# A change to a kernel

A Trainium2 kernel in raw Bass. Each change is traced through the code before it is run; then its result is given, and at the end why.

## The inputs

From the reference program:

~~~python
kernel_name = 'mk_seq_postln_d1_jaxref_r4_234f24'
~~~

The reference program's inputs, by name, type and shape:

~~~text
L0_attn_x: float32 [8, 512, 256]
L0_attn_Wq: float32 [256, 256]
L0_attn_Wk: float32 [256, 256]
L0_attn_Wv: float32 [256, 512]
L0_attn_Wg: float32 [256, 512]
L0_attn_Wo: float32 [512, 256]
L0_attn_gn_weight: float32 [128]
L0_ffn_w_gate: int32 [768, 256]
L0_ffn_w_up: int32 [768, 256]
L0_ffn_w_down: int32 [256, 768]
~~~

## The kernel

This version passes the check below. Parts that the changes do not touch are left out, as marked.

~~~python
from contextlib import ExitStack
import numpy as np
import concourse.bass as bass
from concourse import mybir
F32 = mybir.dt.float32
F32R = mybir.dt.float32r
I32 = mybir.dt.int32
ALU = mybir.AluOpType
ACT = mybir.ActivationFunctionType
P = 128
D = 256
KD = D // P
H = 4
DK = 64
DV = 128
V = H * DV
HID = 768
HB = HID // P
SEQ = 512
TS = SEQ // P
EPS = 1e-5
ROPE_BASE = 10000.0
SCALE = float(np.float32(1.0 / 127.0))
X1T_LAG, DOWN_LAG = 3, 6
FFN_LAG = 4
def rope_tables():
    f32 = np.float32
    inv_freq = (f32(1.0) / np.power(f32(ROPE_BASE), np.arange(0, DK, 2, dtype=f32) / f32(DK))).astype(f32)
    angle = np.outer(np.arange(SEQ, dtype=f32), inv_freq).astype(f32)
    cos, sin = np.cos(angle).astype(np.float64), np.sin(angle).astype(np.float64)
    gamma = 1.0 - np.exp2(-5.0 - np.arange(H))
    steps = np.arange(SEQ) - SEQ // 2
    decay = np.stack([gamma ** steps[:, None] * DK ** -0.5, gamma ** -steps[:, None]], 1)
    wave = np.stack([np.stack([cos, cos], 1), np.stack([-sin, sin], 1)], 1)
    full = decay[:, None, :, :, None, None] * wave[:, :, None, None]
    full = full.reshape(TS, P, 2, 2 * H * DK).transpose(1, 0, 2, 3)
    return np.ascontiguousarray(full.astype(f32))
def build_block(nc, xT, x, w_proj, w_o, gn, w_ffn, rope, out):
    tokens = x.shape[0]
    NT = tokens // P
    NSEQ = NT // TS
    LAST = NT + DOWN_LAG + 1
    FIRST_LOOP = 2
    with ExitStack() as ctx:
        def sb(name, shape, dt=F32):
            return ctx.enter_context(nc.sbuf_tensor(name, shape, dt))
        def bank(name):
            return ctx.enter_context(nc.psum_tensor(name, [P, 512], F32))
        def sem(name):
            return ctx.enter_context(nc.semaphore(name))
# ... lines 51 to 56 left out
        NF = KD * 2 * HID + HB * D
        wf_int = sb("wf_int", [P, NF], I32)
        wp_raw = wf_int[:, 0:3 * KD * 512].bitcast(F32).rearrange("p (c k n) -> p c k n", c=3, k=KD)
        wf_hi = sb("wf_hi", [P, NF], F32R)
        wf_lo = sb("wf_lo", [P, NF], F32R)
# ... lines 62 to 70 left out
        def ffn_part(c):
            return slice(c * NF // 3, (c + 1) * NF // 3)
        def gate_up(w, k, kind, hb):
            at = (k * 2 + kind) * HID + hb * P
            return w[:, at:at + P]
        def down_w(w, hb):
            at = KD * 2 * HID + hb * D
            return w[:, at:at + D]
        xT_raw = sb("xT_raw", [P, 2, KD, 2 * P])
        xT_hi = sb("xT_hi", [P, 2, KD, 2 * P], F32R)
        xT_lo = sb("xT_lo", [P, 2, KD, 2 * P], F32R)
        x_sb = sb("x_sb", [P, 4, D])
        rot_c = sb("rot_c", [P, 512])
        rot_s = sb("rot_s", [P, 512])
        qk = sb("qk", [P, 2, 512])
        kT = sb("kT", [P, 2, 2, P])
        qT = sb("qT", [P, 2, 2, 2, P])
        v_sb = sb("v_sb", [P, 2, V])
        g_sb = sb("g_sb", [P, 2, V])
        attn = sb("attn", [P, 2, H, P])
        state = sb("state", [P, 2, DV])
        sq = sb("sq", [P, P])
        ms = sb("ms", [P, 2, H])
        ms_eps = sb("ms_eps", [P, 2, H])
        rms = sb("rms", [P, 2, H])
        y = sb("y", [P, V])
        yT_hi = sb("yT_hi", [P, V], F32R)
        yT_lo = sb("yT_lo", [P, V], F32R)
        z1 = sb("z1", [P, D])
        st1 = sb("st1", [P, 6])
        mv1 = sb("mv1", [P, 2])
        ve1 = sb("ve1", [P, 1])
        rs1 = sb("rs1", [P, 1])
        x1 = sb("x1", [P, 4, D])
        x1_late = sb("x1_late", [P, 4, D])
        x1T_hi = sb("x1T_hi", [P, 2, KD, 2 * P], F32R)
        x1T_lo = sb("x1T_lo", [P, 2, KD, 2 * P], F32R)
        act_g = sb("act_g", [P, 2, 2 * P])
        h_full = sb("h_full", [P, 2, 2 * P])
        h_hi = sb("h_hi", [P, 2, HB, 2 * P], F32R)
        h_lo = sb("h_lo", [P, 2, HB, 2 * P], F32R)
        z2 = sb("z2", [P, D])
        st2 = sb("st2", [P, 6])
        mv2 = sb("mv2", [P, 2])
        ve2 = sb("ve2", [P, 1])
        rs2 = sb("rs2", [P, 1])
        x2 = sb("x2", [P, 2, D])
        b_rows = [bank("b_rows0"), bank("b_rows1")]
        b_turn = bank("b_turn")
        b_score = bank("b_score")
        b_o = bank("b_o")
        b_state = bank("b_state")
        b_ffn = [bank("b_ffn0"), bank("b_ffn1")]
        wp_in = [sem(f"wp_in{c}") for c in range(3 * KD)]
        wo_in, gn_in = sem("wo_in"), sem("gn_in")
        wf_in = [sem(f"wf_in{c}") for c in range(3)]
        rope_in = [sem(f"rope_in{t}") for t in range(TS)]
        xT_in = [sem(f"xT_in{r}") for r in range(2)]
        x_in = [sem(f"x_in{r}") for r in range(2)]
        consts = sem("consts")
        wp_high, wp_split = sem("wp_high"), sem("wp_split")
        wo_scaled, wo_high, wo_split = sem("wo_scaled"), sem("wo_high"), sem("wo_split")
        filled, wf_high, wf_split = sem("filled"), sem("wf_high"), sem("wf_split")
        wide_counted, wide_summed, wide_known = sem("wide_counted"), sem("wide_summed"), sem("wide_known")
        xT_high, xT_split = sem("xT_high"), sem("xT_split")
        qk_done, v_done, g_done = sem("qk_done"), sem("v_done"), sem("g_done")
        rot_parts, rotated = sem("rot_parts"), sem("rotated")
        qkT_done, qkT_copied = sem("qkT_done"), sem("qkT_copied")
        v_copied, g_gated = sem("v_copied"), sem("g_gated")
        scores_done, masked = sem("scores_done"), sem("masked")
        o_done, state_done, state_copied = sem("o_done"), sem("state_done"), sem("state_copied")
        squared, ms_ready, rms_ready, y_ready = sem("squared"), sem("ms_ready"), sem("rms_ready"), sem("y_ready")
        yT_done, yT_high, yT_split = sem("yT_done"), sem("yT_high"), sem("yT_split")
        wo_done, z1_ready, z1_stats, z1_moments = sem("wo_done"), sem("z1_ready"), sem("z1_stats"), sem("z1_moments")
        z1_var, z1_rstd, x1_ready = sem("z1_var"), sem("z1_rstd"), sem("x1_ready")
        x1T_done, x1T_high, x1T_split = sem("x1T_done"), sem("x1T_high"), sem("x1T_split")
        x1_kept = sem("x1_kept")
        ffn_done = [sem(f"ffn_done{j}") for j in range(3)]
        silu_done = [sem(f"silu_done{j}") for j in range(3)]
        h_ready = [sem(f"h_ready{j}") for j in range(3)]
# ... lines 151 to 155 left out
        def exists(n, lo=0):
            return not isinstance(n, int) or lo <= n < NT
        def is_slot(s, n):
            return isinstance(s, int) and s == n
        def ffn_slot(s):
            return not isinstance(s, int) or FFN_LAG <= s < NT + FFN_LAG
        def states_to(q, t):
            return 3 * q + min(t + 1, TS - 1)
        def row_bank(t, k):
            return b_rows[(5 * t + k) % 2]
        def walk(eng, slot):
            for s in range(FIRST_LOOP * TS):
                slot(s, s // TS, s % TS)
            with eng.Fori(FIRST_LOOP, NSEQ) as q:
                for t in range(TS):
                    slot(TS * q + t, q, t)
            for s in range(NT, LAST):
                slot(s, s // TS, s % TS)
        def walk_to_last(eng, slot):
            for s in range(FIRST_LOOP * TS):
                slot(s, s // TS, s % TS, s + 2 < NT)
            with eng.Fori(FIRST_LOOP, NSEQ - 1) as q:
                for t in range(TS):
                    slot(TS * q + t, q, t, True)
            for s in range(TS * (NSEQ - 1), LAST):
                slot(s, s // TS, s % TS, s + 2 < NT)
        def back(q, t, lag):
            d = t - lag
            return q + d // TS, d % TS
        block = ctx.enter_context(nc.Block())
        @block.sync
        def _(sp):
            def load_xT(pair, ring):
                sp.dma_start(xT_raw[:, ring], xT[:, :, bass.ds(pair * 2 * P, 2 * P)]).then_inc(xT_in[ring], 16)
            def load_x(pair, ring):
                rows = x[bass.ds(pair * 2 * P, 2 * P), :].rearrange("(a p) d -> p a d", p=P)
                sp.dma_start(x_sb[:, 2 * ring:2 * ring + 2, :], rows).then_inc(x_in[ring], 16)
            def load_w_proj(c):
                for k in range(KD):
                    sp.dma_start(wp_raw[:, c, k], w_proj[:, c, k]).then_inc(wp_in[KD * c + k], 16)
# ... lines 196 to 206 left out
            for c in range(3):
                if c == 1:
                    sp.dma_start(rope_sb[:, 2], rope[:, 2]).then_inc(rope_in[2], 16)
                sp.dma_start(wf_int[:, ffn_part(c)], w_ffn[:, ffn_part(c)]).then_inc(wf_in[c], 16)
            sp.dma_start(rope_sb[:, 3], rope[:, 3]).then_inc(rope_in[3], 16)
            load_x(1, 1)
            def slot(s, q, t):
# ... lines 214 to 225 left out
                if exists(n):
                    tn = back(q, t, DOWN_LAG + 1)[1]
                    sp.wait_ge(x2_ready, n + 1)
                    sp.dma_start(out[bass.ds(n * P, P), :], x2[:, tn % 2, :]).then_inc(stored[tn % 2], 16)
            for s in range(0, FIRST_LOOP * TS):
                slot(s, s // TS, s % TS)
# ... lines 232 to 239 left out
        def _(pe):
            def wait_bank(s, k, stages):
                n, banks = len(stages), 2 if len(stages) == len(row_stages) else 1
                for d in range(banks, 6 * n, banks):
                    back_slots, stage = divmod(k - d, n)
                    lag, read = stages[stage]
                    m = s + back_slots - lag
                    if exists(m):
                        pe.wait_ge(read, m + 1)
                        return
            row_stages = [(0, rot_parts), (0, v_copied), (0, g_gated), (2, z1_ready), (DOWN_LAG, z2_ready)]
            turn_stages = [(1, qkT_copied), (X1T_LAG, x1T_split), (2, yT_split)]
            def split_product(dst, stat, mov, begun=False, more=False):
                n = len(stat)
                for i in range(n):
                    (sh, sl), (mh, ml) = stat[i], mov[i]
                    passes = [(sh, mh), (sh, ml), (sl, mh)]
                    passes = [p for p in passes if p[0] is not None and p[1] is not None]
                    for j, (a, b) in enumerate(passes):
                        mm = pe.matmul(dst, a, b, start=(i == 0 and j == 0 and not begun),
                                       stop=(i == n - 1 and j == len(passes) - 1 and not more))
                return mm
            def turn_qk(s, q, t):
                n, tn = s - 1, back(q, t, 1)[1]
                if exists(n):
                    pe.wait_ge(rotated, n + 1)
                    wait_bank(s, 0, turn_stages)
                    for b in range(4):
                        mm = pe.transpose(b_turn[:, b * P:(b + 1) * P], qk[:, tn % 2, b * P:(b + 1) * P], ident[:])
                    mm.then_inc(qkT_done, 1)
            def project(s, q, t, c, done):
                if not exists(s):
                    return
                ring, at = (t // 2) % 2, (t % 2) * P
                stat = [(xT_hi[:, ring, k, at:at + P], xT_lo[:, ring, k, at:at + P]) for k in range(KD)]
                mov = [(wp_hi[:, c, k, :], wp_lo[:, c, k, :]) for k in range(KD)]
                if c == 0:
                    pe.wait_ge(xT_split, s + 1)
                wait_bank(s, c, row_stages)
                if is_slot(s, 0):
                    for k in range(KD):
                        pe.wait_ge(wp_split, KD * c + k + 1)
                        mm = split_product(row_bank(t, c)[:], stat[k:k + 1], mov[k:k + 1], k > 0, k < KD - 1)
                else:
                    mm = split_product(row_bank(t, c)[:], stat, mov)
                mm.then_inc(done, 1)
            def score(s, q, t):
                n, tn = s - 1, back(q, t, 1)[1]
                if exists(n):
                    pe.wait_ge(qkT_copied, n + 1)
                    if exists(n - 1):
                        pe.wait_ge(masked, n)
                    for pr in range(2):
                        mm = pe.matmul(b_score[:, pr * 2 * P:(pr + 1) * 2 * P], kT[:, tn % 2, pr, :],
                                       qT[:, tn % 2, pr].rearrange("p a b -> p (a b)"), start=True, stop=True)
                    mm.then_inc(scores_done, 1)
            def turn_x1(s, q, t):
                n, tn = s - X1T_LAG, back(q, t, X1T_LAG)[1]
                if exists(n):
                    pe.wait_ge(x1_ready, n + 1)
                    wait_bank(s, 1, turn_stages)
                    for k in range(KD):
                        mm = pe.transpose(b_turn[:, k * P:(k + 1) * P], x1[:, tn, k * P:(k + 1) * P], ident[:])
                    mm.then_inc(x1T_done, 1)
            def retain(s, q, t):
                n, (qn, tn) = s - 1, back(q, t, 1)
                if not exists(n):
                    return
                pe.wait_ge(masked, n + 1)
                pe.wait_ge(v_copied, n + 1)
                if exists(n - 1):
                    pe.wait_ge(y_ready, n)
                if tn > 0:
                    pe.wait_ge(state_copied, states_to(qn, tn - 1))
                for h in range(H):
                    dst = b_o[:, h * DV:(h + 1) * DV]
                    if tn > 0:
                        pe.matmul(dst, qT[:, tn % 2, h // 2, h % 2, :], state[:, h // 2, :], start=True, stop=False)
                    mm = pe.matmul(dst, attn[:, tn % 2, h, :], v_sb[:, tn % 2, h * DV:(h + 1) * DV],
                                   start=(tn == 0), stop=True)
                mm.then_inc(o_done, 1)
                if tn < TS - 1:
                    if tn == 0 and exists(n - 2):
                        pe.wait_ge(state_copied, states_to(qn, tn) - 1)
                    for pr in range(2):
                        mm = pe.matmul(b_state[:, pr * 256:(pr + 1) * 256],
                                       qk[:, tn % 2, 256 + pr * P:256 + (pr + 1) * P],
                                       v_sb[:, tn % 2, pr * 256:(pr + 1) * 256],
                                       start=(tn == 0 and pr == 0), stop=(tn == TS - 2),
                                       skip_group_check=True)
                    mm.then_inc(state_done, 1)
            def turn_y(s, q, t):
                n = s - 2
                if exists(n):
                    pe.wait_ge(y_ready, n + 1)
                    wait_bank(s, 2, turn_stages)
                    for h in range(H):
                        mm = pe.transpose(b_turn[:, h * P:(h + 1) * P], y[:, h * P:(h + 1) * P], ident[:])
                    mm.then_inc(yT_done, 1)
            def gate_up_block(s, q, t, j, wide):
                if not ffn_slot(s):
                    return
                f, ring = s - FFN_LAG, ((t - FFN_LAG) // 2) % 2
                hb, dst = 3 * (t % 2) + j, b_ffn[(3 * t + j) % 2]
                if j == 0:
                    pe.wait_ge(x1T_split, s - 2 if t % 2 == 0 else s - 3)
                if j == 2:
                    pe.wait_ge(h_ready[0], f + 1)
                elif exists(f - 1):
                    pe.wait_ge(h_ready[j + 1], f)
                mov = [(x1T_hi[:, ring, k, :], x1T_lo[:, ring, k, :]) for k in range(KD)]
                for kind in range(2):
                    stat = [(gate_up(wf_hi, k, kind, hb), gate_up(wf_lo, k, kind, hb) if wide else None)
                            for k in range(KD)]
                    mm = split_product(dst[:, kind * 256:(kind + 1) * 256], stat, mov)
                mm.then_inc(ffn_done[j], 1)
            def attention_out(s, q, t):
                n = s - 2
                if exists(n):
                    pe.wait_ge(yT_split, n + 1)
                    if is_slot(s, 2):
                        pe.wait_ge(wo_split, 1)
                    wait_bank(s, 3, row_stages)
                    stat = [(yT_hi[:, h * P:(h + 1) * P], yT_lo[:, h * P:(h + 1) * P]) for h in range(H)]
                    mov = [(wo_hi[:, h, :], wo_lo[:, h, :]) for h in range(H)]
                    split_product(row_bank(t, 3)[:, 0:D], stat, mov).then_inc(wo_done, 1)
            def down(s, q, t, wide):
                n = s - DOWN_LAG
                if not exists(n):
                    return
                ring, at = ((t - DOWN_LAG) // 2) % 2, (t % 2) * P
                wait_bank(s, 4, row_stages)
                for j in range(3):
                    pe.wait_ge(h_split[j], s - FFN_LAG if t % 2 == 0 else s - FFN_LAG - 1)
                    stat = [(h_hi[:, ring, hb, at:at + P], h_lo[:, ring, hb, at:at + P]) for hb in (j, 3 + j)]
                    mov = [(down_w(wf_hi, hb), down_w(wf_lo, hb) if wide else None) for hb in (j, 3 + j)]
                    mm = split_product(row_bank(t, 4)[:, 0:D], stat, mov, j > 0, j < 2)
                mm.then_inc(down_done, 1)
            def first_half(s, q, t):
                turn_qk(s, q, t)
                project(s, q, t, 0, qk_done)
                project(s, q, t, 1, v_done)
                score(s, q, t)
                turn_x1(s, q, t)
                project(s, q, t, 2, g_done)
                retain(s, q, t)
            def second_half(s, q, t, wide):
                turn_y(s, q, t)
                gate_up_block(s, q, t, 0, wide)
                gate_up_block(s, q, t, 1, wide)
                attention_out(s, q, t)
                down(s, q, t, wide)
                gate_up_block(s, q, t, 2, wide)
            def slot(s, q, t, wide):
                first_half(s, q, t)
                second_half(s, q, t, wide)
# ... lines 396 to 423 left out
            def rest(wide):
                second_half(FFN_LAG, FFN_LAG // TS, FFN_LAG % TS, wide)
                for s in range(FFN_LAG + 1, FIRST_LOOP * TS):
                    slot(s, s // TS, s % TS, wide)
                with pe.Fori(FIRST_LOOP, NSEQ) as q:
                    for t in range(TS):
                        slot(TS * q + t, q, t, wide)
                drain(wide)
# ... lines 432 to 435 left out
            for c in range(3):
                mm = pe.matmul(b_ffn[0][:, 0:1], ones[:], wide_rows[:, c:c + 1], start=(c == 0), stop=(c == 2))
            mm.then_inc(wide_summed, 1)
            first_half(FFN_LAG, FFN_LAG // TS, FFN_LAG % TS)
            pe.wait_ge(wide_known, 1)
            some_wide = pe.value_load(wide_flag[0:1, 0:1])
            with pe.If(some_wide != 0):
                rest(True)
            with pe.Else():
                rest(False)
        @block.scalar
        def _(act):
            def xT_high_part(s, q, t):
                ring, at = t // 2, (t % 2) * P
                act.wait_ge(xT_in[ring], 16 * (q + 1))
                if exists(s - 4):
                    act.wait_ge(g_done, s - 3)
                act.copy(xT_hi[:, ring, :, at:at + P], xT_raw[:, ring, :, at:at + P]).then_inc(xT_high, 1)
            def gate(s, t, j):
                u, f = (3 * t + j) % 2, s - FFN_LAG
                act.wait_ge(ffn_done[j], f + 1)
                if j == 2:
                    act.wait_ge(h_ready[0], f + 1)
                elif exists(f - 1):
                    act.wait_ge(h_ready[j + 1], f)
                act.activation(act_g[:, u], b_ffn[u][:, 0:256], ACT.Silu, scale=SCALE).then_inc(silu_done[j], 1)
            def high(s, t, j):
                hb, u, f = 3 * (t % 2) + j, (3 * t + j) % 2, s - FFN_LAG
                act.wait_ge(h_ready[j], f + 1)
                if exists(f - 4):
                    act.wait_ge(down_done, f - 2 if t % 2 == 0 else f - 3)
                act.copy(h_hi[:, ((t - FFN_LAG) // 2) % 2, hb], h_full[:, u]).then_inc(h_high[j], 1)
            act.wait_ge(filled, 1)
            act.activation(silu_first[:], half_neg[:, 0:1], ACT.Silu)
            xT_high_part(0, 0, 0)
            xT_high_part(1, 0, 1)
            for c in range(3):
                for k in range(KD):
                    act.wait_ge(wp_in[KD * c + k], 16)
                    act.copy(wp_hi[:, c, k], wp_raw[:, c, k]).then_inc(wp_high, 1)
            def slot(s, q, t, ahead):
                n1, n2, n3 = s - 1, s - 2, s - 3
                q1, t1 = back(q, t, 1)
                if exists(n1):
                    act.wait_ge(qkT_done, n1 + 1)
                    if is_slot(s, 1):
                        act.wait_ge(consts, 1)
                    if exists(n1 - 2):
                        act.wait_ge(o_done, n1 - 1)
                    half = DK
                    src = b_turn[:].rearrange("p (b n) -> p b n", b=4)
                    act.copy(kT[:, t1 % 2], src[:, 2:4, :])
                    for a in range(2):
                        rows = slice(a * half, (a + 1) * half)
                        last = act.copy(qT[rows, t1 % 2, :, a, :], src[rows, 0:2, :])
                    last.then_inc(qkT_copied, 1)
                if ffn_slot(s - 1):
                    high(s - 1, t - 1, 2)
                if ahead:
                    xT_high_part(s + 2, *back(q, t, -2))
                n4 = s - 4
                if exists(n4):
                    t4 = back(q, t, 4)[1]
                    act.wait_ge(x1_ready, n4 + 1)
                    if exists(n4 - 4):
                        act.wait_ge(z2_ready, n4 - 3)
                    act.copy(x1_late[:, t4, :], x1[:, t4, :]).then_inc(x1_kept, 1)
                if exists(s):
                    act.wait_ge(v_done, s + 1)
                    if exists(n2):
                        act.wait_ge(o_done, n2 + 1)
                        q2, t2 = back(q, t, 2)
                        act.wait_ge(state_done, states_to(q2, t2))
                    act.copy(v_sb[:, t % 2], row_bank(t, 1)[:]).then_inc(v_copied, 1)
                if exists(n3):
                    ring, at = ((t - 3) // 2) % 2, ((t - 3) % 2) * P
                    act.wait_ge(x1T_done, n3 + 1)
                    if exists(n3 - 4):
                        act.wait_ge(ffn_done[2], n3 - 2 if (t - 3) % 2 == 0 else n3 - 3)
                    act.copy(x1T_hi[:, ring, :, at:at + P],
                             b_turn[:, 0:KD * P].rearrange("p (k n) -> p k n", k=KD)).then_inc(x1T_high, 1)
                if exists(s):
                    act.wait_ge(g_done, s + 1)
# ... lines 519 to 521 left out
                if exists(n2):
                    act.wait_ge(yT_done, n2 + 1)
                    if exists(n3):
                        act.wait_ge(wo_done, n3 + 1)
                    act.copy(yT_hi[:], b_turn[:]).then_inc(yT_high, 1)
                if exists(n1):
                    act.wait_ge(o_done, n1 + 1)
                    if exists(n1 - 2):
                        act.wait_ge(ms_ready, n1 - 1)
                    for h in range(H):
                        if h > 0 or exists(n1 - 1):
                            act.wait_ge(squared, 4 * n1 + h)
                        act.activation(sq[:], b_o[:, h * DV:(h + 1) * DV], ACT.Square, scale=float(DV) ** -0.5,
                                       accum_out=ms[:, t1 % 2, h:h + 1]).then_inc(squared, 1)
                if exists(n1) and t1 < TS - 1:
                    act.wait_ge(state_done, states_to(q1, t1))
                    for a in range(2):
                        rows = slice(a * DK, (a + 1) * DK)
                        last = act.copy(state[rows], b_state[rows].rearrange("p (c n) -> p c n", c=2)[
                            :, :, a * DV:(a + 1) * DV])
                    last.then_inc(state_copied, 1)
                for c in {1: (0,), 2: (1, 2)}.get(s, ()) if isinstance(s, int) else ():
                    act.wait_ge(wf_in[c], 16)
                    act.copy(wf_hi[:, ffn_part(c)], wf_int[:, ffn_part(c)]).then_inc(wf_high, 1)
                if ffn_slot(s):
                    gate(s, t, 0)
                    gate(s, t, 1)
                    high(s, t, 0)
                    high(s, t, 1)
                    gate(s, t, 2)
            walk_to_last(act, slot)
        @block.vector
        def _(dve):
            for c in range(3):
                for k in range(KD):
                    dve.wait_ge(wp_high, KD * c + k + 1)
                    dve.tensor_tensor(wp_lo[:, c, k], wp_raw[:, c, k], wp_hi[:, c, k].bitcast(F32),
                                      ALU.subtract).then_inc(wp_split, 1)
            def prepare_wo():
                dve.wait_ge(wo_in, 16)
                dve.wait_ge(gn_in, 16)
                dve.tensor_scalar(wo_raw[:], wo_raw[:], gn_sb[:, 0:1], None, ALU.mult).then_inc(wo_scaled, 1)
                dve.wait_ge(wo_scaled, 1)
                dve.tensor_copy(wo_hi[:], wo_raw[:]).then_inc(wo_high, 1)
                dve.wait_ge(wo_high, 1)
                dve.tensor_tensor(wo_lo[:], wo_raw[:], wo_hi[:].bitcast(F32), ALU.subtract).then_inc(wo_split, 1)
            def split_ffn(c):
                part = ffn_part(c)
                dve.wait_ge(wf_high, c + 1)
                dve.tensor_tensor(wf_lo[:, part], wf_int[:, part], wf_hi[:, part].bitcast(F32),
                                  ALU.subtract).then_inc(wf_split, 1)
                dve.wait_ge(wf_split, c + 1)
                dve.tensor_scalar(wf_int[:, part].bitcast(F32), wf_lo[:, part].bitcast(F32), 0.0, None,
                                  ALU.not_equal, ALU.add, accum_out=wide_rows[:, c:c + 1]).then_inc(wide_counted, 1)
            def slot(s, q, t):
                n1, n2, n3, n6 = s - 1, s - 2, s - 3, s - DOWN_LAG
                q1, t1 = back(q, t, 1)
                if is_slot(s, 1):
                    prepare_wo()
                if is_slot(s, 4):
                    dve.wait_ge(wide_summed, 1)
                    dve.tensor_copy(wide_flag[:], b_ffn[0][:, 0:1]).then_inc(wide_known, 1)
                if exists(s):
                    dve.wait_ge(qk_done, s + 1)
                    if isinstance(s, int) and s < TS:
                        dve.wait_ge(rope_in[s], 16)
                    if exists(n1):
                        dve.wait_ge(rotated, n1 + 1)
                    src = row_bank(t, 0)[:]
                    halves = lambda ap: ap.rearrange("p (c e f) -> p c e f", e=2, f=DK // 2)
                    dve.tensor_tensor(rot_c[:], src, rope_sb[:, t, 0, :], ALU.mult)
                    for e in range(2):
                        last = dve.tensor_tensor(halves(rot_s[:])[:, :, e], halves(src)[:, :, 1 - e],
                                                 halves(rope_sb[:, t, 1, :])[:, :, e], ALU.mult)
                    last.then_inc(rot_parts, 1)
                if exists(n3):
                    t3 = back(q, t, 3)[1]
                    dve.wait_ge(z1_rstd, n3 + 1)
                    if exists(n3 - 4):
                        dve.wait_ge(x1_kept, n3 - 3)
                        dve.wait_ge(x1T_done, n3 - 3)
                    dve.tensor_scalar(x1[:, t3, :], z1[:], mv1[:, 0:1], rs1[:, 0:1], ALU.subtract,
                                      ALU.mult).then_inc(x1_ready, 1)
                n7 = s - DOWN_LAG - 1
                if exists(n7):
                    q7, t7 = back(q, t, DOWN_LAG + 1)
                    dve.wait_ge(z2_rstd, n7 + 1)
                    if exists(n7 - 2):
                        dve.wait_ge(stored[t7 % 2], 16 * (2 * q7 + t7 // 2))
                    dve.tensor_scalar(x2[:, t7 % 2, :], z2[:], mv2[:, 0:1], rs2[:, 0:1], ALU.subtract,
                                      ALU.mult).then_inc(x2_ready, 1)
                if exists(s):
                    dve.wait_ge(rot_parts, s + 1)
                    if exists(n2):
                        q2, t2 = back(q, t, 2)
                        dve.wait_ge(qkT_done, n2 + 1)
                        dve.wait_ge(state_done, states_to(q2, t2))
                    dve.tensor_tensor(qk[:, t % 2], rot_c[:], rot_s[:], ALU.add).then_inc(rotated, 1)
                if exists(n1):
                    dve.wait_ge(scores_done, n1 + 1)
                    if is_slot(s, 1):
                        dve.wait_ge(consts, 1)
                    if exists(n1 - 2):
                        dve.wait_ge(o_done, n1 - 1)
                    dve.tensor_tensor(attn[:, t1 % 2].rearrange("p a b -> p (a b)"), b_score[:],
                                      causal[:].rearrange("p a b -> p (a b)"), ALU.mult).then_inc(masked, 1)
                if is_slot(s, 2) or is_slot(s, 3):
                    split_ffn(s - 2)
                if exists(n3):
                    ring, at = ((t - 3) // 2) % 2, ((t - 3) % 2) * P
                    dve.wait_ge(x1T_high, n3 + 1)
                    dve.tensor_tensor(x1T_lo[:, ring, :, at:at + P],
                                      b_turn[:, 0:KD * P].rearrange("p (k n) -> p k n", k=KD),
                                      x1T_hi[:, ring, :, at:at + P].bitcast(F32), ALU.subtract).then_inc(x1T_split, 1)
                if exists(n2):
                    dve.wait_ge(yT_high, n2 + 1)
                    dve.tensor_tensor(yT_lo[:], b_turn[:], yT_hi[:].bitcast(F32), ALU.subtract).then_inc(yT_split, 1)
                def hidden(j):
                    u, f = (3 * t + j) % 2, s - FFN_LAG
                    dve.wait_ge(silu_done[j], f + 1)
                    if j == 2:
                        dve.wait_ge(h_split[0], f + 1)
                    elif exists(f - 1):
                        dve.wait_ge(h_split[j + 1], f)
                    dve.tensor_tensor(h_full[:, u], b_ffn[u][:, 256:512], act_g[:, u], ALU.mult).then_inc(h_ready[j], 1)
                if ffn_slot(s):
                    hidden(0)
                    hidden(1)
                if is_slot(s, 3):
                    split_ffn(2)
                if exists(n1):
                    dve.wait_ge(rms_ready, n1 + 1)
                    dve.wait_ge(g_gated, n1 + 1)
                    if exists(n1 - 1):
                        dve.wait_ge(yT_done, n1)
                    for h in range(H):
                        cols = slice(h * DV, (h + 1) * DV)
                        last = dve.scalar_tensor_tensor(y[:, cols], b_o[:, cols], rms[:, t1 % 2, h:h + 1],
                                                        g_sb[:, t1 % 2, cols], ALU.mult, ALU.mult)
                    last.then_inc(y_ready, 1)
                if exists(n2):
                    q2, t2 = back(q, t, 2)
                    dve.wait_ge(wo_done, n2 + 1)
                    dve.wait_ge(x_in[t2 // 2], 16 * (q2 + 1))
                    if exists(n3):
                        dve.wait_ge(x1_ready, n3 + 1)
                    dve.tensor_tensor(z1[:], row_bank(t, 3)[:, 0:D], x_sb[:, t2, :], ALU.add).then_inc(z1_ready, 1)
                    dve.wait_ge(z1_ready, n2 + 1)
                    dve.bn_stats(st1[:], z1[:]).then_inc(z1_stats, 1)
                if exists(n6):
# ... lines 672 to 676 left out
                    if exists(n2):
                        dve.wait_ge(z1_stats, n2 + 1)
                    dve.scalar_tensor_tensor(z2[:], row_bank(t, 4)[:, 0:D], SCALE * SCALE, x1_late[:, t6, :],
                                             ALU.mult, ALU.add).then_inc(z2_ready, 1)
                if exists(n2):
                    if not exists(n6):
                        dve.wait_ge(z1_stats, n2 + 1)
                    dve.bn_aggr(mv1[:], st1[:]).then_inc(z1_moments, 1)
# ... lines 685 to 691 left out
                if exists(n6):
                    if not ffn_slot(s):
                        dve.wait_ge(z2_stats, n6 + 1)
                    dve.bn_aggr(mv2[:], st2[:]).then_inc(z2_moments, 1)
            walk(dve, slot)
        @block.gpsimd
        def _(pool):
            pool.memset(ident[:], 0.0)
            pool.memset(ones[:], 1.0)
            pool.memset(causal[:], 1.0)
            pool.memset(qT[:], 0.0)
            pool.memset(eps[:], EPS)
            pool.memset(half_neg[:], -0.5).then_inc(filled, 1)
            pool.wait_ge(filled, 1)
            pool.affine_select(out=ident[:], in_=ident[:], compare_op=ALU.not_equal, fill=1.0, base=0,
                               pattern=[[-1, P]], channel_multiplier=1)
            pool.affine_select(out=causal[:], in_=causal[:], compare_op=ALU.is_ge, fill=0.0, base=0,
                               pattern=[[0, H], [1, P]], channel_multiplier=-1).then_inc(consts, 1)
            def split_xT(s, q, t):
                ring, at = t // 2, (t % 2) * P
                pool.wait_ge(xT_high, s + 1)
                pool.tensor_tensor(xT_lo[:, ring, :, at:at + P], xT_raw[:, ring, :, at:at + P],
                                   xT_hi[:, ring, :, at:at + P].bitcast(F32), ALU.subtract).then_inc(xT_split, 1)
            def low(s, t, j):
                u, hb = (3 * t + j) % 2, 3 * (t % 2) + j
                ring = ((t - FFN_LAG) // 2) % 2
                pool.wait_ge(h_high[j], s - FFN_LAG + 1)
                pool.tensor_tensor(h_lo[:, ring, hb], h_full[:, u], h_hi[:, ring, hb].bitcast(F32),
                                   ALU.subtract).then_inc(h_split[j], 1)
            split_xT(0, 0, 0)
            split_xT(1, 0, 1)
            def slot(s, q, t, ahead):
                n1, n2, n6 = s - 1, s - 2, s - DOWN_LAG
                q1, t1 = back(q, t, 1)
                if ffn_slot(s - 1):
                    low(s - 1, t - 1, 2)
                if ahead:
                    split_xT(s + 2, *back(q, t, -2))
                if exists(n1):
                    pool.wait_ge(squared, 4 * n1 + 4)
                    if exists(n1 - 2):
                        pool.wait_ge(y_ready, n1 - 1)
                    pool.tensor_tensor(ms_eps[:, t1 % 2], ms[:, t1 % 2], eps[:], ALU.add).then_inc(ms_ready, 1)
                    pool.wait_ge(ms_ready, n1 + 1)
                    pool.tensor_tensor(rms[:, t1 % 2], ms_eps[:, t1 % 2], half_neg[:], ALU.pow).then_inc(rms_ready, 1)
                def inv_std(n, moments, var, rstd, mv, ve, rs):
                    pool.wait_ge(moments, n + 1)
                    pool.tensor_tensor(ve[:], mv[:, 1:2], eps[:, 0:1], ALU.add).then_inc(var, 1)
                    pool.wait_ge(var, n + 1)
                    pool.tensor_tensor(rs[:], ve[:], half_neg[:, 0:1], ALU.pow).then_inc(rstd, 1)
                if ffn_slot(s):
                    low(s, t, 0)
# ... lines 744 to 749 left out
def kernel(L0_attn_x, L0_attn_Wq, L0_attn_Wk, L0_attn_Wv, L0_attn_Wg, L0_attn_Wo, L0_attn_gn_weight,
# ... lines 751 to 753 left out
    def laid(a):
        return np.ascontiguousarray(np.asarray(a))
    x = laid(L0_attn_x).reshape(-1, D)
    rows = lambda w: w.reshape(-1, P, w.shape[1]).transpose(1, 0, 2)
# ... lines 758 to 770 left out
    args = [nc.dram_tensor(n, a.shape, mybir.dt.from_np(a.dtype), kind="ExternalInput").ap()
            for n, a in arrays.items()]
    out = nc.dram_tensor("out_0", x.shape, F32, kind="ExternalOutput").ap()
# ... lines 774 to 777 left out
~~~

## The check

Each version is built for the chip and then run in the instruction-level simulator with its race detector on. The run must end, and the outputs must be finite and agree with the reference within bounds. A version can fail by a data race, a semaphore race, a deadlock, NaN or inf, wrong values, a read of memory that it has not written, or a refusal by the build. The simulator fills memory that was never written with NaN and refuses most reads of bytes that still belong to an earlier tile.

## Change 1, to the kernel above

~~~diff
--- before.py
+++ after.py
@@ -83,12 +83,15 @@
         rot_c = sb("rot_c", [P, 512])
         rot_s = sb("rot_s", [P, 512])
         qk = sb("qk", [P, 2, 512])
-        kT = sb("kT", [P, 2, 2, P])
-        qT = sb("qT", [P, 2, 2, 2, P])
+        qkT_hi = sb("qkT_hi", [P, 4, P], F32R)
+        qkT_lo = sb("qkT_lo", [P, 4, P], F32R)
+        qdiag_hi = sb("qdiag_hi", [P, 2, 2, P], F32R)
+        qdiag_lo = sb("qdiag_lo", [P, 2, 2, P], F32R)
         v_sb = sb("v_sb", [P, 2, V])
         g_sb = sb("g_sb", [P, 2, V])
-        attn = sb("attn", [P, 2, H, P])
-        state = sb("state", [P, 2, DV])
+        attn = sb("attn", [P, H, P])
+        state_hi = sb("state_hi", [P, 2, 2, DV], F32R)
+        state_lo = sb("state_lo", [P, 2, 2, DV], F32R)
         sq = sb("sq", [P, P])
         ms = sb("ms", [P, 2, H])
         ms_eps = sb("ms_eps", [P, 2, H])
@@ -102,19 +105,18 @@
         ve1 = sb("ve1", [P, 1])
         rs1 = sb("rs1", [P, 1])
         x1 = sb("x1", [P, 4, D])
-        x1_late = sb("x1_late", [P, 4, D])
         x1T_hi = sb("x1T_hi", [P, 2, KD, 2 * P], F32R)
         x1T_lo = sb("x1T_lo", [P, 2, KD, 2 * P], F32R)
-        act_g = sb("act_g", [P, 2, 2 * P])
-        h_full = sb("h_full", [P, 2, 2 * P])
         h_hi = sb("h_hi", [P, 2, HB, 2 * P], F32R)
         h_lo = sb("h_lo", [P, 2, HB, 2 * P], F32R)
         z2 = sb("z2", [P, D])
+        act_g, h_full, x2, x1_late = (
+            wf_int[:, c * 512:(c + n) * 512].bitcast(F32).rearrange("p (r n) -> p r n", r=rings)
+            for c, n, rings in ((0, 1, 2), (1, 1, 2), (2, 1, 2), (3, 2, 4)))
         st2 = sb("st2", [P, 6])
         mv2 = sb("mv2", [P, 2])
         ve2 = sb("ve2", [P, 1])
         rs2 = sb("rs2", [P, 1])
-        x2 = sb("x2", [P, 2, D])
         b_rows = [bank("b_rows0"), bank("b_rows1")]
         b_turn = bank("b_turn")
         b_score = bank("b_score")
@@ -135,10 +137,11 @@
         xT_high, xT_split = sem("xT_high"), sem("xT_split")
         qk_done, v_done, g_done = sem("qk_done"), sem("v_done"), sem("g_done")
         rot_parts, rotated = sem("rot_parts"), sem("rotated")
-        qkT_done, qkT_copied = sem("qkT_done"), sem("qkT_copied")
+        qkT_done, qkT_high, qdiag_high, qkT_split = sem("qkT_done"), sem("qkT_high"), sem("qdiag_high"), sem("qkT_split")
         v_copied, g_gated = sem("v_copied"), sem("g_gated")
         scores_done, masked = sem("scores_done"), sem("masked")
-        o_done, state_done, state_copied = sem("o_done"), sem("state_done"), sem("state_copied")
+        o_done, state_done = sem("o_done"), sem("state_done")
+        state_high, state_split = sem("state_high"), sem("state_split")
         squared, ms_ready, rms_ready, y_ready = sem("squared"), sem("ms_ready"), sem("rms_ready"), sem("y_ready")
         yT_done, yT_high, yT_split = sem("yT_done"), sem("yT_high"), sem("yT_split")
         wo_done, z1_ready, z1_stats, z1_moments = sem("wo_done"), sem("z1_ready"), sem("z1_stats"), sem("z1_moments")
@@ -248,7 +251,7 @@
                         pe.wait_ge(read, m + 1)
                         return
             row_stages = [(0, rot_parts), (0, v_copied), (0, g_gated), (2, z1_ready), (DOWN_LAG, z2_ready)]
-            turn_stages = [(1, qkT_copied), (X1T_LAG, x1T_split), (2, yT_split)]
+            turn_stages = [(1, qkT_split), (X1T_LAG, x1T_split), (2, yT_split)]
             def split_product(dst, stat, mov, begun=False, more=False):
                 n = len(stat)
                 for i in range(n):
@@ -286,12 +289,13 @@
             def score(s, q, t):
                 n, tn = s - 1, back(q, t, 1)[1]
                 if exists(n):
-                    pe.wait_ge(qkT_copied, n + 1)
+                    pe.wait_ge(qkT_split, n + 1)
                     if exists(n - 1):
                         pe.wait_ge(masked, n)
                     for pr in range(2):
-                        mm = pe.matmul(b_score[:, pr * 2 * P:(pr + 1) * 2 * P], kT[:, tn % 2, pr, :],
-                                       qT[:, tn % 2, pr].rearrange("p a b -> p (a b)"), start=True, stop=True)
+                        diag = [w[:, pr].rearrange("p a b -> p (a b)") for w in (qdiag_hi, qdiag_lo)]
+                        mm = split_product(b_score[:, pr * 2 * P:(pr + 1) * 2 * P],
+                                           [(qkT_hi[:, 2 + pr], qkT_lo[:, 2 + pr])], [diag])
                     mm.then_inc(scores_done, 1)
             def turn_x1(s, q, t):
                 n, tn = s - X1T_LAG, back(q, t, X1T_LAG)[1]
@@ -310,17 +314,20 @@
                 if exists(n - 1):
                     pe.wait_ge(y_ready, n)
                 if tn > 0:
-                    pe.wait_ge(state_copied, states_to(qn, tn - 1))
-                for h in range(H):
-                    dst = b_o[:, h * DV:(h + 1) * DV]
+                    pe.wait_ge(state_split, states_to(qn, tn - 1))
+                for pr in range(2):
                     if tn > 0:
-                        pe.matmul(dst, qT[:, tn % 2, h // 2, h % 2, :], state[:, h // 2, :], start=True, stop=False)
-                    mm = pe.matmul(dst, attn[:, tn % 2, h, :], v_sb[:, tn % 2, h * DV:(h + 1) * DV],
-                                   start=(tn == 0), stop=True)
+                        mov = [w[:, pr].rearrange("p a b -> p (a b)") for w in (state_hi, state_lo)]
+                        split_product(b_o[:, pr * 2 * DV:(pr + 1) * 2 * DV], [(qkT_hi[:, pr], qkT_lo[:, pr])],
+                                      [mov], more=True)
+                    for h in (2 * pr, 2 * pr + 1):
+                        mm = pe.matmul(b_o[:, h * DV:(h + 1) * DV], attn[:, h, :],
+                                       v_sb[:, tn % 2, h * DV:(h + 1) * DV],
+                                       start=(tn == 0), stop=True, skip_group_check=True)
                 mm.then_inc(o_done, 1)
                 if tn < TS - 1:
                     if tn == 0 and exists(n - 2):
-                        pe.wait_ge(state_copied, states_to(qn, tn) - 1)
+                        pe.wait_ge(state_split, states_to(qn, tn) - 1)
                     for pr in range(2):
                         mm = pe.matmul(b_state[:, pr * 256:(pr + 1) * 256],
                                        qk[:, tn % 2, 256 + pr * P:256 + (pr + 1) * P],
@@ -467,6 +474,9 @@
                 act.copy(h_hi[:, ((t - FFN_LAG) // 2) % 2, hb], h_full[:, u]).then_inc(h_high[j], 1)
             act.wait_ge(filled, 1)
             act.activation(silu_first[:], half_neg[:, 0:1], ACT.Silu)
+            zero = attn[:].rearrange("p (c a) n -> p c a n", c=2)
+            for diag in (qdiag_hi, qdiag_lo, state_hi, state_lo):
+                act.copy(diag[:], zero)
             xT_high_part(0, 0, 0)
             xT_high_part(1, 0, 1)
             for c in range(3):
@@ -480,15 +490,14 @@
                     act.wait_ge(qkT_done, n1 + 1)
                     if is_slot(s, 1):
                         act.wait_ge(consts, 1)
-                    if exists(n1 - 2):
-                        act.wait_ge(o_done, n1 - 1)
-                    half = DK
+                    if exists(n1 - 1):
+                        act.wait_ge(o_done, n1)
                     src = b_turn[:].rearrange("p (b n) -> p b n", b=4)
-                    act.copy(kT[:, t1 % 2], src[:, 2:4, :])
+                    act.copy(qkT_hi[:], src).then_inc(qkT_high, 1)
                     for a in range(2):
-                        rows = slice(a * half, (a + 1) * half)
-                        last = act.copy(qT[rows, t1 % 2, :, a, :], src[rows, 0:2, :])
-                    last.then_inc(qkT_copied, 1)
+                        rows = slice(a * DK, (a + 1) * DK)
+                        last = act.copy(qdiag_hi[rows, :, a, :], src[rows, 0:2, :])
+                    last.then_inc(qdiag_high, 1)
                 if ffn_slot(s - 1):
                     high(s - 1, t - 1, 2)
                 if ahead:
@@ -537,9 +546,9 @@
                     act.wait_ge(state_done, states_to(q1, t1))
                     for a in range(2):
                         rows = slice(a * DK, (a + 1) * DK)
-                        last = act.copy(state[rows], b_state[rows].rearrange("p (c n) -> p c n", c=2)[
-                            :, :, a * DV:(a + 1) * DV])
-                    last.then_inc(state_copied, 1)
+                        last = act.copy(state_hi[rows, :, a, :], b_state[rows].rearrange(
+                            "p (c n) -> p c n", c=2)[:, :, a * DV:(a + 1) * DV])
+                    last.then_inc(state_high, 1)
                 for c in {1: (0,), 2: (1, 2)}.get(s, ()) if isinstance(s, int) else ():
                     act.wait_ge(wf_in[c], 16)
                     act.copy(wf_hi[:, ffn_part(c)], wf_int[:, ffn_part(c)]).then_inc(wf_high, 1)
@@ -581,6 +590,16 @@
                 if is_slot(s, 4):
                     dve.wait_ge(wide_summed, 1)
                     dve.tensor_copy(wide_flag[:], b_ffn[0][:, 0:1]).then_inc(wide_known, 1)
+                if exists(n1):
+                    src = b_turn[:].rearrange("p (b n) -> p b n", b=4)
+                    dve.wait_ge(qkT_high, n1 + 1)
+                    dve.tensor_tensor(qkT_lo[:], src, qkT_hi[:].bitcast(F32), ALU.subtract)
+                    dve.wait_ge(qdiag_high, n1 + 1)
+                    for a in range(2):
+                        rows = slice(a * DK, (a + 1) * DK)
+                        last = dve.tensor_tensor(qdiag_lo[rows, :, a, :], src[rows, 0:2, :],
+                                                 qdiag_hi[rows, :, a, :].bitcast(F32), ALU.subtract)
+                    last.then_inc(qkT_split, 1)
                 if exists(s):
                     dve.wait_ge(qk_done, s + 1)
                     if isinstance(s, int) and s < TS:
@@ -621,9 +640,9 @@
                     dve.wait_ge(scores_done, n1 + 1)
                     if is_slot(s, 1):
                         dve.wait_ge(consts, 1)
-                    if exists(n1 - 2):
-                        dve.wait_ge(o_done, n1 - 1)
-                    dve.tensor_tensor(attn[:, t1 % 2].rearrange("p a b -> p (a b)"), b_score[:],
+                    if exists(n1 - 1):
+                        dve.wait_ge(o_done, n1)
+                    dve.tensor_tensor(attn[:].rearrange("p a b -> p (a b)"), b_score[:],
                                       causal[:].rearrange("p a b -> p (a b)"), ALU.mult).then_inc(masked, 1)
                 if is_slot(s, 2) or is_slot(s, 3):
                     split_ffn(s - 2)
@@ -659,6 +678,14 @@
                         last = dve.scalar_tensor_tensor(y[:, cols], b_o[:, cols], rms[:, t1 % 2, h:h + 1],
                                                         g_sb[:, t1 % 2, cols], ALU.mult, ALU.mult)
                     last.then_inc(y_ready, 1)
+                if exists(n1) and t1 < TS - 1:
+                    dve.wait_ge(state_high, states_to(q1, t1))
+                    for a in range(2):
+                        rows = slice(a * DK, (a + 1) * DK)
+                        last = dve.tensor_tensor(state_lo[rows, :, a, :], b_state[rows].rearrange(
+                            "p (c n) -> p c n", c=2)[:, :, a * DV:(a + 1) * DV],
+                            state_hi[rows, :, a, :].bitcast(F32), ALU.subtract)
+                    last.then_inc(state_split, 1)
                 if exists(n2):
                     q2, t2 = back(q, t, 2)
                     dve.wait_ge(wo_done, n2 + 1)
@@ -699,7 +726,7 @@
             pool.memset(ident[:], 0.0)
             pool.memset(ones[:], 1.0)
             pool.memset(causal[:], 1.0)
-            pool.memset(qT[:], 0.0)
+            pool.memset(attn[:], 0.0)
             pool.memset(eps[:], EPS)
             pool.memset(half_neg[:], -0.5).then_inc(filled, 1)
             pool.wait_ge(filled, 1)
~~~

### Trace

1. Hunks, in order.
- Buffers: `kT`, `qT` and `state` become `qkT_hi/lo`, `qdiag_hi/lo` and `state_hi/lo`. `attn` drops to one ring.
- `act_g`, `h_full`, `x2` and `x1_late` become views of `wf_int`.
- Semaphores: `qkT_copied` becomes `qkT_high`, `qdiag_high`, `qkT_split`; `state_copied` becomes `state_high`, `state_split`.
- PE: the turn stage, `score` and `retain` use the split operands; banks `b_turn`, `b_score`, `b_o`.
- ACT: zero copies, `qkT_hi`/`qdiag_hi` copies, `state_hi`.
- DVE: `qkT_lo`, `qdiag_lo`, `state_lo`, and the `attn` wait.
- Pool: the memset moves from `qT` to `attn`.

2. Space and view shapes. New buffers add six times 2048 B = 12288 B. Removed bytes are 2048 + 4096 + 2048 + 1024 + 4096 + 2048 + 2048 + 2048 = 19456 B, so the total shrinks. NF = 3072 + 1536 = 4608 columns. The views are `act_g` 0:512, `h_full` 512:1024, `x2` 1024:1536 and `x1_late` 1536:2560, with row lengths 256, 256, 256, 256. All match the old shapes.

3. Does `x1_late` overwrite part 1 (1536:3072) while `split_ffn(1)` still uses it? DVE slot 3 increments `x1_ready` before it runs `split_ffn(1)`, and ACT slot 4 waits `x1_ready >= 1`, which alone is too weak. However, ACT slot 4 first waits `qkT_done >= 4`. PE's `turn_qk` at slot 4 calls `wait_bank(4, 0, turn_stages)`: k - d = -1, stage 2, m = 4 - 1 - 2 = 1, so `yT_split >= 2`. That increment is on DVE slot 3 after `split_ffn(1)`. The view is ordered by that line.

4. `act_g` and `h_full` are first written at slot 4 after `ffn_done[0]`. PE's gate block runs after `pe.wait_ge(wide_known, 1)`, and DVE increments that after all three `split_ffn` calls in program order. `x2` is first written at slot 7. ACT's reads of `wf_int` were in slots 1 and 2, and `split_ffn` waits `wf_high`. The wait before `wide_summed` is in omitted lines, but the DVE order suffices here. Closed.

5. Who writes the zero blocks? Pool memsets `attn` before `filled`; ACT waits `filled`, then copies the [P,2,2,128] view into four tensors of that shape. PE's first reads come through `qkT_split` and `state_split`, incremented after waits on later ACT instructions. DVE's first `attn` write needs `scores_done`, later than all ACT zero reads. ACT's overwrite at slot 1 waits `qkT_done`, which depends on `xT_split` and `xT_high`, queued after the zero copies. Closed.

6. Reuse of single-ring `qkT_*`. At slot s, n1 = s - 1. For s = 2, ACT waits `o_done >= 1`; tile 0's `score` and the `b_o` matmuls of its `retain` are done. DVE's low writes wait `qkT_high >= 2`, after that wait. At s = 9, `o_done >= 8` means tile 7 retained. For the last tile, s = NT, the wait is `o_done >= NT - 1`. `attn` gets the same wait on DVE. Closed.

7. Deadlock? DVE slot s waits on ACT slot s, which waits on PE `turn_qk(s)` and `o_done` of tile s - 2. `turn_qk` needs `rotated` from DVE slot s - 1. `retain` of tile s - 2 runs in PE slot s - 1 and needs `masked` (DVE slot s - 1) and `state_split` of tile s - 3 (DVE slot s - 2). At slot 4 DVE publishes `wide_known` before the new waits. No cycle.

8. `b_turn` release. PE's `turn_x1` has k = 1, d = 1, stage 0, so it waits `qkT_split >= s`. DVE increments it after `qdiag_high`, so both readers are done. No PE write meets a read.

9. Do ACT and DVE read `b_turn` together? `qkT_high` lets DVE start `dve.tensor_tensor(qkT_lo[:], src, ...)`, while ACT continues with `act.copy(qdiag_hi[rows, ...], src[rows, 0:2, :])`. Nothing orders these two reads. The Trainium skill's PSUM page says ScalarE-read with VectorE-read on one bank × quadrant raises `PSUM_COLLISION` on silicon. So this is a real hardware hazard. No bytes are written, so an ordinary data-race rule finds no conflict; whether the simulator reports read against read is not settled by the printed lines. It stays open.

10. Score values. The stationary is the K pair `qkT_hi[:, 2 + pr]` and the moving operand is [P, 256] of block-diagonal Q. Three passes keep all but low times low. `mov=[diag]` unpacks as two entries. All operands are F32R, written as F32R by ACT or DVE. Values agree.

11. `b_o` accumulation for tn > 0. At pr = 0 the product starts on columns 0:256, then heads 0 and 1 add with start False. At pr = 1 the start clears bits over the bank, but columns 0:256 are already finished and keep their data. Heads 2 and 3 then add. At tn = 0 each head starts and finishes alone. The zero off-diagonal blocks of `state_*` give each head its own state. Does the check object to pr = 0's open group? The closing matmuls carry `stop=True, skip_group_check=True`; the flag's exact effect is not settled here, but the arithmetic holds.

12. State. ACT writes `state_hi` after `o_done >= n1 + 1`, so tile n1 has read the old state. DVE waits `state_high`, after both ACT halves, before it reads `b_state`, so no shared read exists here. PE's next accumulation waits `state_split(tn - 1)`, or 3·qn at tn = 0. With three increments per sequence the counts match. Partition starts 0 and 64 are quadrant starts, and each DVE subtract takes one PSUM input, which is legal.

13. Weighing. Values, counts, aliases and zero fill all close. The riskiest aliased write is `x1_late`, closed by `yT_split >= 2` through `qkT_done >= 4`. An open item is the shared ACT/DVE read of `b_turn`; if reported, it is a bank conflict. As it involves no write, the forecast leans towards a pass, with B the main alternative.

Verdict before the run: it passes the check (chance of passing: 60 in 100).

### Result

The version failed with a data race.

~~~text
PsumBankConflict: PSUM bank conflict (core 0): DVE READ(b_turn) and the earlier Activation READ(b_turn) both use PSUM bank 2, partitions 0-31, and nothing orders them: the earlier instruction is Activation instruction #18 and engine DVE is only synchronized with Activation instructions through #17.
Prior Instruction I-3125 : ACT TensorCopy out=[dt.float32r@qdiag_hi_set:[[512, 64], [256, 2], [1, 128]]] in=[dt.float32@b_turn_set:[[512, 64], [1, 256]]] 
Current Instruction I-4067 : DVE TensorTensor wait:S[qkT_high]>=1 out=[dt.float32r@qkT_lo_set:[[512, 128], [1, 512]]] in=[dt.float32@b_turn_set:[[512, 128], [1, 512]], dt.float32@qkT_hi_set:[[512, 128], [1, 512]]] op=AluOpType.subtract 
~~~

## Why change 1 failed

Another version passed the same check. Against the failing version (the hunks that bear on the fault; 2 others are left out):

~~~diff
--- before.py
+++ after.py
@@ -137,7 +137,8 @@
         xT_high, xT_split = sem("xT_high"), sem("xT_split")
         qk_done, v_done, g_done = sem("qk_done"), sem("v_done"), sem("g_done")
         rot_parts, rotated = sem("rot_parts"), sem("rotated")
-        qkT_done, qkT_high, qdiag_high, qkT_split = sem("qkT_done"), sem("qkT_high"), sem("qdiag_high"), sem("qkT_split")
+        qkT_done, qkT_high, qkT_split = sem("qkT_done"), sem("qkT_high"), sem("qkT_split")
+        qdiag_high, qdiag_low = sem("qdiag_high"), sem("qdiag_low")
         v_copied, g_gated = sem("v_copied"), sem("g_gated")
         scores_done, masked = sem("scores_done"), sem("masked")
         o_done, state_done = sem("o_done"), sem("state_done")
@@ -289,7 +291,8 @@
             def score(s, q, t):
                 n, tn = s - 1, back(q, t, 1)[1]
                 if exists(n):
-                    pe.wait_ge(qkT_split, n + 1)
+                    pe.wait_ge(qdiag_high, n + 1)
+                    pe.wait_ge(qdiag_low, n + 1)
                     if exists(n - 1):
                         pe.wait_ge(masked, n)
                     for pr in range(2):
@@ -494,9 +497,10 @@
                         act.wait_ge(o_done, n1)
                     src = b_turn[:].rearrange("p (b n) -> p b n", b=4)
                     act.copy(qkT_hi[:], src).then_inc(qkT_high, 1)
+                    act.wait_ge(qkT_high, n1 + 1)
                     for a in range(2):
                         rows = slice(a * DK, (a + 1) * DK)
-                        last = act.copy(qdiag_hi[rows, :, a, :], src[rows, 0:2, :])
+                        last = act.copy(qdiag_hi[rows, :, a, :], qkT_hi[rows, 0:2, :].bitcast(F32))
                     last.then_inc(qdiag_high, 1)
                 if ffn_slot(s - 1):
                     high(s - 1, t - 1, 2)
@@ -593,13 +597,12 @@
                 if exists(n1):
                     src = b_turn[:].rearrange("p (b n) -> p b n", b=4)
                     dve.wait_ge(qkT_high, n1 + 1)
-                    dve.tensor_tensor(qkT_lo[:], src, qkT_hi[:].bitcast(F32), ALU.subtract)
-                    dve.wait_ge(qdiag_high, n1 + 1)
+                    dve.tensor_tensor(qkT_lo[:], src, qkT_hi[:].bitcast(F32), ALU.subtract).then_inc(qkT_split, 1)
+                    dve.wait_ge(qkT_split, n1 + 1)
                     for a in range(2):
                         rows = slice(a * DK, (a + 1) * DK)
-                        last = dve.tensor_tensor(qdiag_lo[rows, :, a, :], src[rows, 0:2, :],
-                                                 qdiag_hi[rows, :, a, :].bitcast(F32), ALU.subtract)
-                    last.then_inc(qkT_split, 1)
+                        last = dve.tensor_copy(qdiag_lo[rows, :, a, :], qkT_lo[rows, 0:2, :].bitcast(F32))
+                    last.then_inc(qdiag_low, 1)
                 if exists(s):
                     dve.wait_ge(qk_done, s + 1)
                     if isinstance(s, int) and s < TS:
~~~

At slot 1, ACT issues `act.copy(qkT_hi[:], src).then_inc(qkT_high, 1)` and then two `qdiag_hi` copies that read `src`, a view of `b_turn`. DVE waits only `dve.wait_ge(qkT_high, n1 + 1)` before `dve.tensor_tensor(qkT_lo[:], src, ...)`. That wait covers Activation #17. I-3125 is #18, the first `qdiag_hi` copy (64 partitions), so it and I-4067 may read bank 2, partitions 0-31, together. `qdiag_high` is awaited only after that subtract.

The deciding rule, in the message and the PSUM page alike, is that two engines on one bank × quadrant need an order, reads against reads included. The parent kernel had ACT alone read `b_turn` for q and k. Its x1T and yT splits have one ACT read each, which `x1T_high` or `yT_high` marks complete before DVE reads.

The repair cures it. ACT waits `qkT_high` and fills `qdiag_hi` from `qkT_hi` in SBUF. DVE fills `qdiag_lo` from `qkT_lo` after its own wait. Each engine then reads the bank once, ordered by `qkT_high`. `score` waits `qdiag_high` and `qdiag_low`, while `qkT_split` can release the bank at the subtract.

A chip would be harmed when the reads overlap: the page measured error 1004 and mostly wrong data for colliding readers. This kernel on a chip: not run.

The trace in hindsight. Step 9 found the exact pair and cited the right page, then left it open: "No bytes are written, so an ordinary data-race rule finds no conflict". Step 13 turned that into a pass: "As it involves no write, the forecast leans towards a pass". The assumption that the checker follows written bytes only was never supported. Step 13 itself names a bank conflict as the way this pair could fail, and the page includes reads against reads, so the unordered pair should have decided for a failure. Slot 1 is enough: the `qkT_high` increment sits on the copy before the two `qdiag_hi` copies.

Step 8 is right that both readers finish before PE writes, but that protects the bank from PE only, not the readers from each other. Step 11 left the group check open; the failing version stopped at slot 1, before `retain` with tn > 0, so this run does not settle it. The recounted numbers hold: 12288 B added, 19456 B removed, `yT_split >= 2` at slot 4.

To carry over. When a PSUM evacuation is split between ACT and DVE, check that what DVE awaits covers ACT's last read of that bank × quadrant, not only its first. Treat an unordered read pair of two engines there as a conflict even when nothing is written.
